# A change to a kernel

A Trainium2 kernel in Tile for eight cores. Each change is traced through the code before it is run; then its result is given, and at the end why.

## The inputs

From the reference program:

~~~python
kernel_name = 'mk_audio_tower_d1_tok_audfeat1024_r4_dab1db'
~~~

The reference program's inputs, by name, type and shape, before any split over the cores:

~~~text
x: bfloat16 [16, 128, 750]
L0_tok_W: bfloat16 [256, 128]
L0_tok_b: bfloat16 [256]
L0_attn_Wd: bfloat16 [2, 256, 64]
L0_attn_bd: bfloat16 [2, 64]
L0_attn_Wi: bfloat16 [2, 256, 64]
L0_attn_bi: bfloat16 [2, 64]
L0_attn_A_log: bfloat16 [2, 64]
L0_attn_Wo: bfloat16 [2, 64, 256]
L0_attn_bo: bfloat16 [2, 256]
L0_attn_Ws: bfloat16 [2, 64, 256]
L0_attn_bs: bfloat16 [2, 256]
L0_attn_gamma: bfloat16 [256]
L0_attn_beta: bfloat16 [256]
L0_ffn_router_w: bfloat16 [16, 256]
L0_ffn_correction_bias: bfloat16 [16]
L0_ffn_gate_w: bfloat16 [16, 256, 64]
L0_ffn_up_w: bfloat16 [16, 256, 64]
L0_ffn_down_w: bfloat16 [16, 64, 256]
L0_ffn_shared_gate_w: bfloat16 [512, 256]
L0_ffn_shared_up_w: bfloat16 [512, 256]
L0_ffn_shared_down_w: bfloat16 [256, 512]
~~~

## The kernel

This version passes the check below.

~~~python
import numpy as np
import ml_dtypes
import concourse.tile as tile
from contextlib import ExitStack
from concourse import mybir
from concourse.replica_groups import get_cc_xor_peer_info
BF = mybir.dt.bfloat16
F32 = mybir.dt.float32
AF = mybir.ActivationFunctionType
ALU = mybir.AluOpType
AX = mybir.AxisListType
NT = 12
P = 125
T = 750
EPS = 1e-5
CAP = 30.0
def input_shard_spec():
    return {"x": (("core_a", "core_b", "hbm"), None, None)}
def _bf(a):
    return np.ascontiguousarray(a.astype(ml_dtypes.bfloat16))
def _ewma_consts():
    a = 0.9
    s = np.arange(T)[:, None]
    t = np.arange(T)[None, :]
    d = np.abs(t - s).astype(np.float64)
    wf = np.where(s == 0, 1.0, 0.1) * np.where(t >= s, a ** d, 0.0)
    wb = np.where(s == T - 1, 1.0, 0.1) * np.where(t <= s, a ** d, 0.0)
    K = 0.5 * (wf + wb)
    k0 = np.stack([K[P * i:P * i + P, P * i:P * i + P] for i in (0, 1, 5)], axis=1)
    V = np.zeros((P, 6, 12))
    C = np.zeros((12, T))
    p = np.arange(P)
    for m in range(6):
        vf = 0.05 * a ** (P - 1 - p)
        vb = 0.05 * a ** p
        if m == 0:
            vf[0] *= 10.0
        if m == 5:
            vb[-1] *= 10.0
        V[:, m, m] = vf
        V[:, m, 6 + m] = vb
        for i in range(6):
            if i > m:
                C[m, P * i:P * i + P] = a ** (p + 1 + P * (i - m - 1))
            if i < m:
                C[6 + m, P * i:P * i + P] = a ** (P - p + P * (m - i - 1))
    return k0, V, C
def _blobs():
    k0, V, C = _ewma_consts()
    ident = np.eye(128)
    cen = (np.eye(256) - 1.0 / 256).reshape(2, 128, 256).transpose(1, 0, 2).reshape(128, 512)
    pad = lambda z: np.concatenate([z, np.zeros((128 - z.shape[0], z.shape[1]))], 0)
    ones = np.full((128, 64), 1.0 / 256)
    a = np.concatenate([pad(k0.reshape(P, 375)), pad(V.reshape(P, 72))], 1)
    sel = np.zeros((5, 256))
    sel[[0, 2, 4], 64] = 1.0
    sel[[0, 2, 4], 128 + 0] = 1.0
    b = np.concatenate([cen, ones, pad(sel)], 1)
    lt = np.zeros((4, 4))
    for g in range(4):
        lt[g, :g] = -1e-38
    r = np.tile(lt.reshape(1, 16), (128, 1)).astype(np.float32)
    return _bf(ident), _bf(a), _bf(C), _bf(b), r
def kernel(tc, ins, outs):
    nc = tc.nc
    out = outs[0]
    cI, cA, cC, cB, cR = _blobs()
    dI = nc.inline_tensor(cI, name="cblob_i")
    dA = nc.inline_tensor(cA, name="cblob_a")
    dC = nc.inline_tensor(cC, name="cblob_c")
    dB = nc.inline_tensor(cB, name="cblob_b")
    dR = nc.inline_tensor(cR, name="cblob_r")
    V, S, G, PE = nc.vector, nc.scalar, nc.gpsimd, nc.tensor
    EN = mybir.EngineType
    with ExitStack() as es:
        wp = es.enter_context(tc.sbuf_pool(name="w", bufs=1))
        wf = es.enter_context(tc.sbuf_pool(name="wf", bufs=4))
        pp = es.enter_context(tc.psum_pool(name="ps", bufs=8))
        es.enter_context(tc.manual_schedule(engines={EN.PE, EN.Activation, EN.DVE, EN.Pool, EN.SP}))
        wks = ExitStack()
        wk = wks.enter_context(tc.sbuf_pool(name="wk", bufs=2))
        def sb(shape, dt=BF, name=None):
            return wp.tile(shape, dt, name=name)
        def ps(shape=(128, 512), dt=F32):
            return pp.tile(list(shape), dt, tag="ps", name="ps")
        wt = sb([128, 512], name="wt")
        V.memset(wt[:], 0.0)
        xs = sb([128, 2, T], name="xs")
        ident_t = sb([128, 128], name="ident")
        nc.scalar.dma_start(out=ident_t[:], in_=dI[:, :])
        nc.sync.dma_start(out=xs[:, 0, :], in_=ins["x"][0, :, :])
        A = sb([128, 447], name="A")
        nc.scalar.dma_start(out=A[:], in_=dA[:, :])
        nc.sync.dma_start(out=xs[:, 1, :], in_=ins["x"][1, :, :])
        W = sb([128, 2, 128], name="W")
        nc.scalar.dma_start(out=W[:], in_=ins["L0_tok_W"].rearrange("(k p) c -> p k c", p=128))
        S.preload_act_table_set("natural_log_exp_and_others")
        B = sb([128, 832], name="B")
        nc.sync.dma_start(out=B[:], in_=dB[:, :])
        Cc = sb([12, T], name="Cc")
        nc.gpsimd.dma_start(out=Cc[:], in_=dC[:, :])
        R5 = sb([5, 256], name="R5")
        nc.gpsimd.dma_start(out=R5[0:1, :], in_=ins["L0_tok_b"][None, :])
        nc.gpsimd.dma_start(out=R5[1:3, :], in_=ins["L0_attn_bo"][:, :])
        nc.gpsimd.dma_start(out=R5[3:5, :], in_=ins["L0_attn_bs"][:, :])
        V6 = sb([6, 64], name="V6")
        nc.gpsimd.dma_start(out=V6[0:2, :], in_=ins["L0_attn_bd"][:, :])
        nc.gpsimd.dma_start(out=V6[2:4, :], in_=ins["L0_attn_bi"][:, :])
        nc.gpsimd.dma_start(out=V6[4:6, :], in_=ins["L0_attn_A_log"][:, :])
        Wdi = sb([128, 2, 2, 128], name="Wdi")
        nc.sync.dma_start(out=Wdi[:, :, :, 0:64].rearrange("p l k n -> p (l k) n"),
                          in_=ins["L0_attn_Wd"].rearrange("l (k p) n -> p (l k) n", p=128))
        nc.sync.dma_start(out=Wdi[:, :, :, 64:128].rearrange("p l k n -> p (l k) n"),
                          in_=ins["L0_attn_Wi"].rearrange("l (k p) n -> p (l k) n", p=128))
        WoS = sb([128, 2, 256], name="WoS")
        WsS = sb([128, 2, 256], name="WsS")
        for h in range(2):
            nc.sync.dma_start(out=WoS[64 * h:64 * h + 64], in_=ins["L0_attn_Wo"].rearrange("l n d -> n l d"))
            nc.sync.dma_start(out=WsS[64 * h:64 * h + 64], in_=ins["L0_attn_Ws"].rearrange("l n d -> n l d"))
        sg = sb([128, 4, 256], name="sg")
        su = sb([128, 4, 256], name="su")
        sd = sb([128, 2, 512], name="sd")
        nc.sync.dma_start(out=sg[:], in_=ins["L0_ffn_shared_gate_w"].rearrange("(k p) c -> p k c", p=128))
        nc.sync.dma_start(out=su[:], in_=ins["L0_ffn_shared_up_w"].rearrange("(k p) c -> p k c", p=128))
        rw = sb([16, 256], name="rw")
        nc.sync.dma_start(out=rw[:], in_=ins["L0_ffn_router_w"][:, :])
        Rc = sb([128, 16], F32, name="Rc")
        nc.sync.dma_start(out=Rc[:], in_=dR[:, :])
        cb16 = sb([128, 16], name="cb16")
        nc.sync.dma_start(out=cb16[:], in_=ins["L0_ffn_correction_bias"][None, :].broadcast_to([128, 16]))
        gwr = sb([128, 2, 16, 64], name="gwr")
        uwr = sb([128, 2, 16, 64], name="uwr")
        dwn = sb([128, 12, 256], name="dwn")
        for k in range(2):
            nc.sync.dma_start(out=gwr[:, k], in_=ins["L0_ffn_gate_w"][:, 128 * k:128 * k + 128, :].rearrange("e p h -> p e h"))
            nc.sync.dma_start(out=uwr[:, k], in_=ins["L0_ffn_up_w"][:, 128 * k:128 * k + 128, :].rearrange("e p h -> p e h"))
        nc.sync.dma_start(out=sd[:], in_=ins["L0_ffn_shared_down_w"].rearrange("(k p) c -> p k c", p=128))
        for m in range(8):
            nc.sync.dma_start(out=dwn[:, 4 + m, :], in_=ins["L0_ffn_down_w"][:, 8 * m:8 * m + 8, :])
        ident = ident_t[:]
        def k0(i):
            v = 0 if i == 0 else (2 if i == 5 else 1)
            return A[0:P, 125 * v:125 * v + 125]
        def vrow(i):
            return A[0:P, 375 + 12 * i:387 + 12 * i]
        cen = B[:, 0:512].rearrange("p (k m) -> p k m", k=2)
        ones = B[:, 512:576]
        sel = B[0:5, 576:832].rearrange("p (b m) -> p b m", b=2)
        one128 = sb([128, 128], name="one128")
        G.memset(one128[:], 1.0 / 256)
        BD = sb([128, 2, 2, 128], name="BD")
        G.memset(BD[:], 0.0)
        ZZ = sb([128, 2, 256], name="ZZ")
        ZZc = sb([128, 4, 256], name="ZZc")
        for b in range(2):
            G.memset(ZZc[64 - 64 * b:128 - 64 * b, b, :], 0.0)
        stz = sb([128, 2, 128], name="stz")
        G.memset(stz[:], 0.0)
        G.memset(stz[64:128, 0, 64:65], 1.0)
        G.memset(stz[0:64, 1, 0:1], 1.0)
        V6d = sb([6, 2, 64], name="V6d")
        for dp in range(2):
            G.tensor_copy(V6d[:, dp, :], V6[:])
        hsx = sb([128, 2, T], name="hsx")
        ob = sb([128, NT, 256], name="ob")
        def warm(n, rhs=None):
            w = ps()
            for _ in range(n):
                PE.matmul(w[:], lhsT=wt[:, 0:128], rhs=wt[:] if rhs is None else rhs, start=True, stop=True)
        warm(6)
        xT = sb([P, 2, 6, 128], name="xT")
        E = sb([128, 2, T], name="E")
        for b in range(2):
            for hf, cp in enumerate((V.tensor_copy, S.copy)):
                pt = ps((P, 3, 128), BF)
                for i in range(3):
                    PE.transpose(pt[:, i, :], xs[:, b, P * (3 * hf + i):P * (3 * hf + i) + P], ident)
                cp(xT[:, b, 3 * hf:3 * hf + 3], pt[:])
        vs = sb([12, 2, 128], name="vs")
        for b in range(2):
            pv = ps((12, 128))
            for i in range(6):
                PE.matmul(pv[:], lhsT=vrow(i), rhs=xT[:, b, i, :], start=(i == 0), stop=(i == 5))
            (V.tensor_copy if b == 0 else S.copy)(vs[:, b, :], pv[:])
            if b == 0:
                T1 = sb([128, 2, 128], name="T1")
                p1 = ps()
                for m in range(2):
                    for k in range(2):
                        PE.matmul(p1[:, 128 * m:128 * m + 128], lhsT=cen[:, k, 128 * m:128 * m + 128], rhs=W[:, k, :], start=(k == 0), stop=(k == 1))
                S.copy(T1[:].rearrange("p k n -> p (k n)"), p1[:, 0:256])
        def ewma(b, j):
            pe = ps()
            PE.matmul(pe[:, 0:375], lhsT=vs[:, b, :], rhs=Cc[:, 375 * j:375 * j + 375], start=True, stop=False)
            for q in range(3):
                i = 3 * j + q
                PE.matmul(pe[:, P * q:P * q + P], lhsT=xT[:, b, i, :], rhs=k0(i), start=False, stop=(q == 2))
            return pe
        sq = sb([128, 2, T], name="sq")
        r1 = sb([128, T], F32, name="r1")
        M = sb([128, 128], name="M")
        bcf = sb([128, 2], F32, name="bcf")
        bcb = sb([128, 2], name="bcb")
        bsq = sb([128, 2], name="bsq")
        g2 = sb([128, 1], F32, name="g2")
        eps1 = sb([128, 1], F32, name="eps1")
        bcol = sb([128, 8], F32, name="bcol")
        def quad(b, j):
            py = ps()
            PE.matmul(py[:, 0:375], lhsT=M[:], rhs=E[:, b, 375 * j:375 * j + 375], start=True, stop=True)
            return py
        def prod(py, b, j):
            cs = slice(375 * j, 375 * j + 375)
            V.scalar_tensor_tensor(sq[:, b, cs], py[:, 0:375], g2[:, 0:1], E[:, b, cs], op0=ALU.add, op1=ALU.mult)
        def ones_sum(j):
            pr = ps()
            for b in range(2):
                PE.matmul(pr[64 * b:64 * b + 64, 0:375], lhsT=ones, rhs=sq[:, b, 375 * j:375 * j + 375], start=True, stop=True)
            return pr
        def ln1(pr, j):
            S.activation(r1[:, 375 * j:375 * j + 375], pr[:, 0:375], AF.Ln, bias=eps1[:])
        def exp1(j):
            cs = slice(375 * j, 375 * j + 375)
            S.activation(r1[:, cs], r1[:, cs], AF.Exp, scale=-0.5)
        pE00 = ewma(0, 0)
        p1 = ps()
        for k in range(2):
            PE.matmul(p1[:, 8 * k:8 * k + 5], lhsT=R5[:, 128 * k:128 * k + 128], rhs=ident[0:5, 0:5], start=True, stop=True)
        RT = sb([128, 2, 5], name="RT")
        S.copy(RT[:], p1[:, 0:16].rearrange("p (k f) -> p k f", k=2)[:, :, 0:5])
        rs = sb([128, 2, 2], name="rs")
        G.tensor_tensor(rs[:, :, 0:1], RT[:, :, 1:2], RT[:, :, 3:4], op=ALU.add)
        rsf = sb([128, 2, 1], F32, name="rsf")
        G.tensor_tensor(rsf[:], RT[:, :, 0:1], RT[:, :, 2:3], op=ALU.add)
        G.tensor_tensor(rs[:, :, 1:2], rsf[:], RT[:, :, 4:5], op=ALU.add)
        G.memset(ob[96:128], 0.0)
        G.memset(hsx[64:128, 0, :], 1.0)
        G.memset(hsx[0:64, 1, :], 1.0)
        mhalf = sb([P, NT], F32, name="mhalf")
        G.memset(mhalf[:], -0.5)
        epsc = sb([128, 1], F32, name="epsc")
        G.memset(epsc[:], EPS)
        pM = ps()
        for k in range(2):
            PE.matmul(pM[:, 0:128], lhsT=T1[:, k, :], rhs=T1[:, k, :], start=(k == 0), stop=(k == 1))
        S.copy(M[:], pM[:, 0:128])
        V.tensor_copy(E[:, 0, 0:375], pE00[:, 0:375])
        pb = ps()
        for m in range(2):
            for k in range(2):
                PE.matmul(pb[:, m:m + 1], lhsT=cen[:, k, 128 * m:128 * m + 128], rhs=RT[:, k, 0:1], start=(k == 0), stop=(k == 1))
        pE10 = ewma(1, 0)
        S.copy(E[:, 1, 0:375], pE10[:, 0:375])
        V.tensor_copy(bcb[:], pb[:, 0:2])
        V.tensor_copy(bcf[:], pb[:, 0:2])
        V.tensor_tensor(bsq[:], bcf[:], bcf[:], op=ALU.mult)
        y00 = quad(0, 0)
        pg = ps()
        for k in range(2):
            PE.matmul(pg[:, 0:1], lhsT=W[:, k, :], rhs=bcb[:, k:k + 1], start=(k == 0), stop=(k == 1))
        for k in range(2):
            PE.matmul(pg[:, 1:2], lhsT=one128[:], rhs=bsq[:, k:k + 1], start=(k == 0), stop=(k == 1))
        Gm = sb([128, 2, 64], name="Gm")
        p1 = ps()
        for k in range(2):
            PE.matmul(p1[:, 0:128], lhsT=T1[:, k, :], rhs=Wdi[:, 0, k, :], start=(k == 0), stop=(k == 1))
        S.copy(Gm[:].rearrange("p u n -> p (u n)"), p1[:, 0:128])
        V.tensor_scalar(g2[:], pg[:, 0:1], 2.0, None, op0=ALU.mult)
        V.tensor_scalar(eps1[:], pg[:, 1:2], EPS, None, op0=ALU.add)
        pE01 = ewma(0, 1)
        y10 = quad(1, 0)
        prod(y00, 0, 0)
        S.copy(E[:, 0, 375:750], pE01[:, 0:375])
        pE11 = ewma(1, 1)
        prod(y10, 1, 0)
        S.copy(E[:, 1, 375:750], pE11[:, 0:375])
        y01 = quad(0, 1)
        pr0 = ones_sum(0)
        y11 = quad(1, 1)
        def pre0(j, u):
            pd = ps()
            for b in range(2):
                PE.matmul(pd[64 * b:64 * b + 64, 0:375], lhsT=Gm[:, u, :], rhs=E[:, b, 375 * j:375 * j + 375], start=True, stop=True)
            return pd
        pd0 = pre0(0, 0)
        pc6 = ps()
        for u in range(2):
            for dp in range(2):
                hh = slice(64 * dp, 64 * dp + 64)
                for k in range(2):
                    PE.matmul(pc6[hh, u:u + 1], lhsT=Wdi[:, 0, k, 64 * u:64 * u + 64], rhs=bcb[:, k:k + 1], start=(k == 0), stop=(k == 1))
                for k in range(2):
                    PE.matmul(pc6[hh, 2 + u:3 + u], lhsT=Wdi[:, 1, k, 64 * u:64 * u + 64], rhs=rs[:, k, 0:1], start=(k == 0), stop=(k == 1))
        for m in range(2):
            for k in range(2):
                PE.matmul(pc6[:, 10 + m:11 + m], lhsT=cen[:, k, 128 * m:128 * m + 128], rhs=rs[:, k, 1:2], start=(k == 0), stop=(k == 1))
        PE.matmul(pc6[:, 4:10], lhsT=V6d[:].rearrange("p a n -> p (a n)"), rhs=ident[0:6, 0:6], start=True, stop=True)
        prod(y01, 0, 1)
        prod(y11, 1, 1)
        vc = sb([128, 12], F32, name="vc")
        V.tensor_copy(vc[:], pc6[:, 0:12])
        nA = sb([128, 2], F32, name="nA")
        at = sb([128, 2], F32, name="at")
        hs1 = sb([128, T], name="hs1")
        hs2 = sb([128, T], name="hs2")
        def soft_t(xd, bd):
            t = wk.tile([128, 375], F32, name="t")
            V.tensor_scalar(t[:], xd, bd, CAP, op0=ALU.add, op1=ALU.min)
            return t
        def soft_e(t):
            S.activation(t[:], t[:], AF.Exp)
            S.activation(t[:], t[:], AF.Ln, bias=1.0)
        def delta(xd, bd, t):
            dl = wk.tile([128, 375], F32, name="dl")
            V.scalar_tensor_tensor(dl[:], xd, bd, t[:], op0=ALU.add, op1=ALU.max)
            return dl
        def decay(l, dl):
            dc = wk.tile([128, 375], F32, name="dc")
            S.activation(dc[:], dl[:], AF.Exp, scale=nA[:, l:l + 1])
            return dc
        def drive(xu, bu, dl):
            dr = wk.tile([128, 375], F32, name="dr")
            V.scalar_tensor_tensor(dr[:], xu, bu, dl[:], op0=ALU.add, op1=ALU.mult)
            return dr
        def scan(hs, j, dc, dr):
            V.tensor_tensor_scan(hs[:, 375 * j:375 * j + 375], dc[:], dr[:],
                                 0.0 if j == 0 else hs[:, 374:375], op0=ALU.mult, op1=ALU.add)
        def xdel(pd, g, j):
            xd = wk.tile([128, 375], F32, name="xd")
            V.scalar_tensor_tensor(xd[:], pd[:, 0:375], g, r1[:, 375 * j:375 * j + 375], op0=ALU.add, op1=ALU.mult)
            return xd
        gw = sb([128, 2, 12, 128], name="gw")
        uw = sb([128, 2, 12, 128], name="uw")
        def permute(dst, srcr, k):
            G.tensor_copy(dst[:, k, 4:12, :].rearrange("p m (e r) -> p m e r", e=16),
                          srcr[:, k].rearrange("p e (m r) -> p m e r", m=8))
        def turn(src):
            pt = ps((128, 4, 128), BF)
            for m in range(4):
                PE.transpose(pt[:, m, :], src(m), ident)
            return pt
        pu0 = pre0(0, 1)
        ln1(pr0, 0)
        exp1(0)
        ue0 = wk.tile([128, 375], F32, name="ue")
        S.activation(ue0[:], pu0[:, 0:375], AF.Identity, bias=vc[:, 1:2])
        xu0 = wk.tile([128, 375], F32, name="xu")
        G.tensor_tensor(xu0[:], ue0[:], r1[:, 0:375], op=ALU.mult)
        pr1 = ones_sum(1)
        pd1, pu1 = pre0(1, 0), pre0(1, 1)
        xd0 = xdel(pd0, vc[:, 0:1], 0)
        t0 = soft_t(xd0[:], vc[:, 4:5])
        V.tensor_scalar(at[:], vc[:, 8:10], CAP, None, op0=ALU.min)
        ln1(pr1, 1)
        exp1(1)
        S.activation(t0[:], t0[:], AF.Exp)
        S.activation(at[:], at[:], AF.Exp)
        S.activation(t0[:], t0[:], AF.Ln, bias=1.0)
        S.activation(at[:], at[:], AF.Ln, bias=1.0)
        xd1 = xdel(pd1, vc[:, 0:1], 1)
        t1 = soft_t(xd1[:], vc[:, 4:5])
        dl0 = delta(xd0[:], vc[:, 4:5], t0)
        V.tensor_tensor(at[:], at[:], vc[:, 8:10], op=ALU.max)
        V.tensor_scalar(nA[:], at[:], -1.0, None, op0=ALU.mult)
        ue1 = wk.tile([128, 375], F32, name="ue")
        S.activation(ue1[:], pu1[:, 0:375], AF.Identity, bias=vc[:, 1:2])
        xu1 = wk.tile([128, 375], F32, name="xu")
        G.tensor_tensor(xu1[:], ue1[:], r1[:, 375:750], op=ALU.mult)
        permute(gw, gwr, 0)
        permute(uw, uwr, 0)
        permute(gw, gwr, 1)
        trs = []
        for s, srcw in enumerate((WoS, WsS)):
            tr = sb([128, 4, 128], name=f"tr{s}")
            trs.append((tr, turn(lambda q: srcw[:, q // 2, 128 * (q % 2):128 * (q % 2) + 128])))
        pgw = [turn(lambda m: sg[:, m, 128 * k:128 * k + 128]) for k in range(2)]
        warm(11)
        soft_e(t1)
        dc0 = decay(0, dl0)
        dr0 = drive(xu0[:], vc[:, 6:7], dl0)
        dl1 = delta(xd1[:], vc[:, 4:5], t1)
        S.copy(trs[0][0][:], trs[0][1][:])
        dc1 = decay(0, dl1)
        scan(hs1, 0, dc0, dr0)
        S.copy(trs[1][0][:], trs[1][1][:])
        dr1 = drive(xu1[:], vc[:, 6:7], dl1)
        V.tensor_tensor(bcol[:, 4:5], vc[:, 2:3], vc[:, 5:6], op=ALU.add)
        V.tensor_tensor(bcol[:, 5:6], vc[:, 3:4], vc[:, 7:8], op=ALU.add)
        scan(hs1, 1, dc1, dr1)
        zmp = ps()
        for s in range(2):
            tr = trs[s][0]
            p1 = ps()
            for k in range(2):
                PE.matmul(p1[:, 0:128], lhsT=tr[:, k, :], rhs=Wdi[:, 1, k, :], start=(k == 0), stop=(k == 1))
            for k in range(2):
                PE.matmul(zmp[:, s:s + 1], lhsT=tr[:, 2 + k, :], rhs=ones[:, 0:1], start=(k == 0), stop=(k == 1))
            for q in range(2):
                S.copy(BD[64 * q:64 * q + 64, s, :, 64 * q:64 * q + 64],
                       p1[64 * q:64 * q + 64, 0:128].rearrange("p (u n) -> p u n", u=2))
        zm = sb([128, 4], F32, name="zm")
        for k in range(2):
            S.copy(gw[:, k, 0:4, :], pgw[k][:])
        V.tensor_copy(zm[:, 0:2], zmp[:, 0:2])
        for b in range(2):
            hh = slice(64 * b, 64 * b + 64)
            for dst, srcw, c in ((b, WoS, 0), (2 + b, WsS, 1)):
                G.tensor_tensor(ZZc[hh, dst, :], srcw[hh, 1, :], zm[hh, c:c + 1].broadcast_to([64, 256]), op=ALU.subtract)
        permute(uw, uwr, 1)
        pds = []
        def state_mm(u, j):
            pd = ps()
            PE.matmul(pd[:, 0:375], lhsT=BD[:, 0, u, :], rhs=hs1[:, 375 * j:375 * j + 375], start=True, stop=False)
            pds.append(pd)
        def const_mm(i, u):
            PE.matmul(pds[i][:, 0:375], lhsT=BD[:, 1, u, :], rhs=hs1[:, T - 1:T].broadcast_to([128, 375]), start=False, stop=True)
        WT = sb([128, 256], name="WT")
        WcT = sb([128, 256], name="WcT")
        p1 = ps()
        for k in range(2):
            PE.matmul(p1[:, 0:256], lhsT=W[:, k, :], rhs=cen[:, k, :], start=(k == 0), stop=(k == 1))
        S.copy(WcT[:], p1[:, 0:256])
        state_mm(0, 0)
        state_mm(1, 0)
        const_mm(0, 0)
        state_mm(0, 1)
        const_mm(2, 0)
        state_mm(1, 1)
        const_mm(3, 1)
        const_mm(1, 1)
        t0 = soft_t(pds[0][:, 0:375], bcol[:, 4:5])
        t1 = soft_t(pds[2][:, 0:375], bcol[:, 4:5])
        soft_e(t0)
        dl0 = delta(pds[0][:, 0:375], bcol[:, 4:5], t0)
        soft_e(t1)
        dr0 = drive(pds[1][:, 0:375], bcol[:, 5:6], dl0)
        rT = sb([128, 2, 16], name="rT")
        pr = ps((128, 2, 16), BF)
        for k in range(2):
            PE.transpose(pr[:, k, :], rw[:, 128 * k:128 * k + 128], ident[0:16, 0:16])
        puw = [turn(lambda m: su[:, m, 128 * k:128 * k + 128]) for k in range(2)]
        dc0 = decay(1, dl0)
        ue = wk.tile([128, 375], F32, name="ue")
        S.activation(ue[:], pds[3][:, 0:375], AF.Identity, bias=bcol[:, 5:6])
        dl1 = delta(pds[2][:, 0:375], bcol[:, 4:5], t1)
        dc1 = decay(1, dl1)
        scan(hs2, 0, dc0, dr0)
        dr1 = wk.tile([128, 375], F32, name="dr")
        G.tensor_tensor(dr1[:], ue[:], dl1[:], op=ALU.mult)
        scan(hs2, 1, dc1, dr1)
        for k in range(2):
            S.copy(uw[:, k, 0:4, :], puw[k][:])
        S.copy(rT[:], pr[:])
        for k in range(2):
            pt = turn(lambda m: sd[:, k, 128 * m:128 * m + 128])
            S.copy(dwn[:, 0:4, 128 * k:128 * k + 128], pt[:])
        warm(5, uw[:, 1, 4:8, :])
        WX = sb([128, 2, 256], name="WX")
        cc2 = sb([128, 2, 2], F32, name="cc2")
        xfT = sb([128, 2, NT * P], name="xfT")
        ve = sb([P, NT], F32, name="ve")
        rr = sb([P, NT], name="rr")
        for b in range(2):
            hh = slice(64 * b, 64 * b + 64)
            G.tensor_copy(ZZ[hh, b, :], WsS[hh, 1, :])
            G.tensor_copy(WX[hh, b, :], WoS[hh, 1, :])
        for b in range(2):
            hh = slice(64 * b, 64 * b + 64)
            G.tensor_copy(stz[hh, b, 64 - 64 * b:65 - 64 * b], hs2[hh, T - 1:T])
        for b in range(2):
            hh = slice(64 * b, 64 * b + 64)
            G.tensor_copy(hsx[hh, b, :], hs2[hh, :])
        pm, aux, xcs, s2s, rbs = {}, {}, {}, {}, {}
        def hc2(c):
            b, j = divmod(c, 2)
            cs = slice(375 * j, 375 * j + 375)
            for m in range(2):
                ms = slice(128 * m, 128 * m + 128)
                pm[c, m] = ps()
                PE.matmul(pm[c, m][:, 0:375], lhsT=WcT[:, ms], rhs=E[:, b, cs], start=True, stop=False)
                PE.matmul(pm[c, m][:, 0:375], lhsT=ZZc[:, b, ms], rhs=hs2[:, cs], start=False, stop=True)
        def cen2(c, m, eng):
            if m == 0:
                xcs[c] = wf.tile([128, 2, 375], BF, name="xcc")
            col = cc2[:, c // 2, m:m + 1]
            if eng is S:
                S.activation(xcs[c][:, m, :], pm[c, m][:, 0:375], AF.Identity, bias=col)
            else:
                V.tensor_scalar(xcs[c][:, m, :], pm[c, m][:, 0:375], col, None, op0=ALU.add)
        def sq2(c):
            s2s[c] = wf.tile([128, 2, 375], BF, name="s2")
            V.tensor_tensor(s2s[c][:], xcs[c][:], xcs[c][:], op=ALU.mult)
        def var2(c):
            aux[c] = ps()
            for q in range(3):
                for m in range(2):
                    PE.matmul(aux[c][0:P, q:q + 1], lhsT=s2s[c][:, m, P * q:P * q + P], rhs=one128[:, 0:1], start=(m == 0), stop=(m == 1))
        def ve2(c):
            gs = slice(3 * c, 3 * c + 3)
            V.tensor_scalar(ve[:, gs], aux[c][0:P, 0:3], EPS, None, op0=ALU.add)
            G.tensor_tensor(rr[:, gs], ve[:, gs], mhalf[:, gs], op=ALU.pow)
        def lnexp2(c):
            gs = slice(3 * c, 3 * c + 3)
            S.activation(ve[:, gs], aux[c][0:P, 0:3], AF.Ln, bias=epsc[0:P])
            S.activation(rr[:, gs], ve[:, gs], AF.Exp, scale=-0.5)
        def norm_ps(c):
            for m in range(2):
                V.tensor_tensor(xfT[:, m, 375 * c:375 * c + 375], xcs[c][:, m, :], aux[c][:, 16:391], op=ALU.mult)
        def rstd2(c):
            for q in range(3):
                g = 3 * c + q
                PE.matmul(aux[c][:, 16 + P * q:16 + P * q + P], lhsT=rr[:, g:g + 1].broadcast_to([P, 128]), rhs=ident[0:P, 0:P], start=True, stop=True)
        def rcopy2(c):
            rbs[c] = wf.tile([128, 375], BF, name="rb")
            S.copy(rbs[c][:], aux[c][:, 16:391])
        def norm2(c):
            V.tensor_tensor(xfT[:, :, 375 * c:375 * c + 375], xcs[c][:], rbs[c][:, None, :].broadcast_to([128, 2, 375]), op=ALU.mult)
        hc2(0)
        for b in range(2):
            hh = slice(64 * b, 64 * b + 64)
            pcc = ps()
            for m in range(2):
                PE.matmul(pcc[:, m:m + 1], lhsT=ZZc[hh, 2 + b, 128 * m:128 * m + 128], rhs=hs2[hh, T - 1:T], start=True, stop=True)
            V.tensor_tensor(cc2[:, b, :], pcc[:, 0:2], vc[:, 10:12], op=ALU.add)
        hc2(2)
        s2s[0] = wf.tile([128, 2, 375], BF, name="s2")
        for m in range(2):
            S.activation(s2s[0][:, m, :], pm[0, m][:, 0:375], AF.Square, bias=cc2[:, 0, m:m + 1])
        var2(0)
        hc2(1)
        cen2(0, 0, V)
        cen2(0, 1, V)
        cen2(2, 0, S)
        lnexp2(0)
        S.preload_act_table_set("silu_and_others")
        cen2(2, 1, V)
        sq2(2)
        rstd2(0)
        norm_ps(0)
        hc2(3)
        var2(2)
        ve2(2)
        cen2(1, 0, V)
        cen2(1, 1, V)
        cen2(3, 0, S)
        cen2(3, 1, S)
        sq2(1)
        def ln2_rest():
            sq2(3)
            yield
            rstd2(2)
            norm_ps(2)
            yield
            var2(1)
            ve2(1)
            yield
            var2(3)
            ve2(3)
            yield
            rstd2(1)
            norm_ps(1)
            yield
            rstd2(3)
            norm_ps(3)
            yield
        wks.close()
        evp = es.enter_context(tc.sbuf_pool(name="evp", bufs=1))
        every = [evp.tile([128, 8, 3, 256], BF, name=f"every{c}") for c in range(4)]
        def residual_pieces():
            for b in range(2):
                oh = slice(64 - 64 * b, 128 - 64 * b)
                p1 = ps()
                PE.matmul(p1[:, 0:256], lhsT=sel[:, b, :], rhs=R5[:], start=True, stop=True)
                S.copy(ZZ[oh, b, :], p1[oh, 0:256])
                yield
            p1 = ps()
            for k in range(2):
                PE.matmul(p1[:, 128 * k:128 * k + 128], lhsT=W[:, k, :], rhs=ident, start=True, stop=True)
            S.copy(WT[:], p1[:, 0:256])
            yield
            for b in range(2):
                oh = slice(64 - 64 * b, 128 - 64 * b)
                p1 = ps()
                PE.matmul(p1[:, 0:256], lhsT=stz[:, b, :], rhs=ZZ[:, b, :], start=True, stop=True)
                S.copy(WX[oh, b, :], p1[oh, 0:256])
                yield
        N = NT
        lg = sb([P, N, 16], F32, name="lg")
        cb = sb([128, 16], F32, name="cb")
        cw = sb([P, N, 16, 8], name="cw")
        cbc = xs[:].rearrange("p b t -> p (b t)")
        mkp = sb([P, N, 20], F32, name="mkp")
        mrp = sb([P, N, 20], F32, name="mrp")
        def pool_late():
            G.tensor_copy(cb[:], cb16[:])
            G.memset(mkp[:, :, 16:20], -3e30)
            yield
        def rt(shape, name, dt=F32):
            return sb([P] + shape, dt, name=name)
        def logits(gs):
            pl = ps((P, 6, 16))
            for i, g in enumerate(gs):
                for k in range(2):
                    yield lambda g=g, i=i, k=k: PE.matmul(pl[:, i, :], lhsT=xfT[:, k, P * g:P * g + P], rhs=rT[:, k, :], start=(k == 0), stop=(k == 1))
            g0 = gs[0]
            S.activation(lg[:].rearrange("p (b j q) h -> p b j (q h)", b=2, j=2)[:, :, g0 // 3], pl[:].rearrange("p (b q) h -> p b (q h)", b=2), AF.Tanh, scale=0.5)
        def router():
            fl = lambda a: a.rearrange("p a b -> p (a b)")
            sc = rt([N, 16], "sc")
            V.tensor_scalar(sc[:], lg[:], 0.5, 0.5, op0=ALU.mult, op1=ALU.add)
            yield
            sbv = rt([N, 16], "sbv")
            V.tensor_tensor(sbv[:], sc[:], cb[0:P, None, :].broadcast_to([P, N, 16]), op=ALU.add)
            pr = sbv[:].rearrange("p t (g h) -> p (t g) h", h=2)
            mx = rt([N * 4, 2], "mx")
            sm = rt([N * 4, 2], "sm")
            V.tensor_tensor(fl(mx[:]), pr[:, :, 0], pr[:, :, 1], op=ALU.max)
            V.tensor_tensor(fl(sm[:]), pr[:, :, 0], pr[:, :, 1], op=ALU.add)
            yield
            ga = rt([N * 4], "ga")
            gs = rt([N, 4], "gs")
            V.tensor_tensor(ga[:], sm[:, :, 0], sm[:, :, 1], op=ALU.max)
            V.tensor_tensor(fl(gs[:]), mx[:, :, 0], mx[:, :, 1], op=ALU.add)
            V.tensor_tensor(fl(gs[:]), fl(gs[:]), ga[:], op=ALU.max)
            yield
            gj = gs[:, :, None, :].broadcast_to([P, N, 4, 4])
            gi = gs[:, :, :, None].broadcast_to([P, N, 4, 4])
            c1 = rt([N, 4, 4], "c1")
            V.tensor_tensor(c1[:], gj, gi, op=ALU.subtract)
            V.tensor_tensor(c1[:], c1[:], Rc[0:P, None, :].broadcast_to([P, N, 16]).rearrange("p t (a b) -> p t a b", a=4), op=ALU.is_gt)
            yield
            rk = rt([N * 4], "rk")
            V.tensor_reduce(rk[:], c1[:].rearrange("p t a b -> p (t a) b"), axis=AX.X, op=ALU.add)
            pen = rt([N, 4], "pen")
            V.tensor_scalar(fl(pen[:]), rk[:], 1.5, -1e30, op0=ALU.is_gt, op1=ALU.mult)
            V.tensor_tensor(mkp[:, :, 0:16].rearrange("p t (g e) -> p t g e", g=4), sbv[:].rearrange("p t (g e) -> p t g e", g=4),
                            pen[:, :, :, None].broadcast_to([P, N, 4, 4]), op=ALU.add)
            yield
            t8 = rt([N, 8], "t8")
            for g in range(N):
                V.max(t8[:, g, :], mkp[:, g, 0:16])
            yield
            V.memset(t8[:, :, 4:8], -3e30)
            for g in range(N):
                V.match_replace(mrp[:, g, :], t8[:, g, :], mkp[:, g, :], -5e30)
            yield
            wv = rt([N, 16], "wv")
            V.scalar_tensor_tensor(wv[:], mrp[:, :, 0:16], -4e30, sc[:], op0=ALU.is_lt, op1=ALU.mult)
            ws = rt([N], "ws")
            V.tensor_reduce(ws[:], wv[:], axis=AX.X, op=ALU.add)
            V.tensor_scalar(ws[:], ws[:], 1e-20, None, op0=ALU.add)
            V.reciprocal(ws[:], ws[:])
            V.tensor_tensor(wv[:], wv[:], ws[:, :, None].broadcast_to([P, N, 16]), op=ALU.mult)
            yield
            for c in range(4):
                V.tensor_copy(cw[:, 3 * c:3 * c + 3], wv[:, 3 * c:3 * c + 3, :, None].broadcast_to([P, 3, 16, 8]))
            yield
        def spread(c):
            pc = ps()
            for q in range(3):
                g = 3 * c + q
                PE.matmul(pc[:, P * q:P * q + P], lhsT=cw[:, g].rearrange("p e r -> p (e r)"), rhs=ident[0:P, 0:P], start=True, stop=True)
            S.copy(cbc[:, 375 * c:375 * c + 375], pc[:, 0:375])
        H = sb([128, 12, NT * P], name="H")
        filler = []
        def fill():
            if filler:
                f = next(filler[0], None)
                if f is None:
                    filler.pop(0)
                else:
                    f()
        def gate_up(m, t0, n, how):
            cs = slice(t0, t0 + n)
            pg = ps()
            for k in range(2):
                PE.matmul(pg[:, 0:n], lhsT=gw[:, k, m, :], rhs=xfT[:, k, cs], start=(k == 0), stop=(k == 1))
                fill()
            pu = ps()
            for k in range(2):
                PE.matmul(pu[:, 0:n], lhsT=uw[:, k, m, :], rhs=xfT[:, k, cs], start=(k == 0), stop=(k == 1))
                fill()
            sl = wf.tile([128, 500], BF, name="sl")
            S.activation(sl[:, 0:n], pg[:, 0:n], AF.Silu)
            if how == "p":
                uc = wf.tile([128, 500], BF, name="uc")
                S.copy(uc[:, 0:n], pu[:, 0:n])
                G.tensor_tensor(H[:, m, cs], sl[:, 0:n], uc[:, 0:n], op=ALU.mult)
                return
            if how != "d":
                s2 = wf.tile([128, 500], BF, name="sw")
                (G if how == "wg" else V).tensor_tensor(s2[:, 0:n], sl[:, 0:n], cbc[:, cs], op=ALU.mult)
                sl = s2
            V.tensor_tensor(H[:, m, cs], sl[:, 0:n], pu[:, 0:n], op=ALU.mult)
        outv = out.rearrange("b t d -> (b t) d").rearrange("(r g p) d -> p r g d", r=8, p=P)
        def down(g, eng):
            b, i = divmod(g, 6)
            ts = slice(P * i, P * i + P)
            po = ps((P, 256))
            PE.matmul(po[:], lhsT=E[:, b, ts], rhs=WT[:], start=True, stop=False)
            PE.matmul(po[:], lhsT=hsx[:, b, ts], rhs=WX[:, b, :], start=False, stop=False)
            for m in range(12):
                PE.matmul(po[:], lhsT=H[:, m, P * g:P * g + P], rhs=dwn[:, m, :], start=False, stop=(m == 11))
            if eng is S:
                S.copy(ob[0:P, g, :], po[:])
            else:
                V.tensor_copy(ob[0:P, g, :], po[:])
        def slot(g0, n):
            c, q0 = divmod(g0, 3)
            return every[c][:].rearrange("p r q d -> p (r q d)")[:, 2048 * q0:2048 * (q0 + n)].rearrange("p (r f) -> p r f", r=8)
        def send(cc, parts):
            for arm in tc.SwitchCoreId([EN.Pool, EN.SP], n=128):
                rank = arm.logical % 8
                to = get_cc_xor_peer_info(arm.logical, rank, node_id_4=arm.node_id_4)
                for sem, g0, n in parts:
                    cc.remote_dma(slot(g0, n)[:, rank], ob[:, g0:g0 + n].rearrange("p q d -> p (q d)"), remote_sem=sem,
                                  pid=to.peer_pid, routing_id=to.peer_routing_id, dma_engine_mask=to.peer_dma_mask)
                if rank:
                    continue
                total = 0
                for r in range(8):
                    fr = get_cc_xor_peer_info(arm.logical + r, r, node_id_4=arm.node_id_4)
                    total += bin(fr.peer_dma_mask).count("1")
                for sem, g0, n in parts:
                    ev = slot(g0, n)
                    cc.wait_inc(sem, total, acquire=[ev])
                    land = ev.rearrange("p r (q d) -> p r q d", q=n)
                    for q in range(n):
                        nc.sync.dma_start(out=outv[0:112, :, g0 + q, :], in_=land[0:112, :, q])
                        nc.sync.dma_start(out=outv[112:P, :, g0 + q, :], in_=land[112:P, :, q])
        rit = router()
        def step(n=1):
            for _ in range(n):
                next(rit, None)
        def shared(u):
            c, m = divmod(u, 4)
            c = (0, 2, 1, 3)[c]
            gate_up(m, 375 * c, 375, "p" if u % 2 == 0 or u in (1, 11, 13) else "d")
        rp = residual_pieces()
        lr = ln2_rest()
        pl = pool_late()
        for u in range(16):
            shared(u)
            next(lr, None)
            if u == 3:
                filler.append(logits([0, 1, 2, 6, 7, 8]))
            elif u == 7:
                filler.append(logits([3, 4, 5, 9, 10, 11]))
            if u >= 7:
                next(pl, None)
            if u >= 11:
                step(2)
            if u >= 7:
                next(rp, None)
        step(20)
        for _ in pl:
            pass
        for _ in rp:
            pass
        step(20)
        sends = [[(0, 3)], [(3, 3)], [(6, 1), (7, 1), (8, 1)], [(9, 1), (10, 1), (11, 1)]]
        with tc.collective(replica_groups=[list(range(8))], shared_outs=[e[:] for e in every], sems=8) as cc:
            sems = iter(cc.sems)
            def flush(c):
                for g in range(3 * c, 3 * c + 3):
                    down(g, S)
                send(cc, [(next(sems), g0, n) for g0, n in sends[c]])
            for m in range(4, 12):
                gate_up(m, 0, 375, "d" if m in (6, 9) else "p")
                if m == 10:
                    spread(0)
                elif m == 11:
                    spread(1)
            for m0 in (4, 6, 8, 10):
                V.tensor_tensor(H[:, m0:m0 + 2, 0:375], H[:, m0:m0 + 2, 0:375], cbc[:, None, 0:375].broadcast_to([128, 2, 375]), op=ALU.mult)
            for c in range(1, 4):
                for m in range(4, 12):
                    gate_up(m, 375 * c, 375, "wg" if (m % 2 == 0 and m < 11) else "wd")
                    if m == 6:
                        flush(c - 1)
                    if c == 1 and m in (4, 5):
                        spread(m - 2)
            flush(3)
~~~

## The check

Each version is built for the chip and then run in the instruction-level simulator with its race detector on. The run must end, and the outputs must be finite and agree with the reference within bounds. A version can fail by a data race, a semaphore race, a deadlock, NaN or inf, wrong values, a read of memory that it has not written, or a refusal by the build. The simulator fills memory that was never written with NaN and refuses most reads of bytes that still belong to an earlier tile. Tile gives a tile its slot at its first write; tiles of one tag take their slots in the order in which the code first writes them, while other ready work may be reordered; a deadlock over slots is found when the kernel is built.

## Change 1, to the kernel above

~~~diff
--- before.py
+++ after.py
@@ -276,6 +276,14 @@
         S.copy(E[:, 1, 375:750], pE11[:, 0:375])
         y01 = quad(0, 1)
         pr0 = ones_sum(0)
+        pc6 = ps()
+        def col6(pc, l, u, rhs, o):
+            for dp in range(2):
+                for k in range(2):
+                    PE.matmul(pc[64 * dp:64 * dp + 64, o:o + 1], lhsT=Wdi[:, l, k, 64 * u:64 * u + 64], rhs=rhs(k), start=(k == 0), stop=(k == 1))
+        for u in range(2):
+            col6(pc6, 0, u, lambda k: bcb[:, k:k + 1], u)
+        PE.matmul(pc6[:, 2:8], lhsT=V6d[:].rearrange("p a n -> p (a n)"), rhs=ident[0:6, 0:6], start=True, stop=True)
         y11 = quad(1, 1)
         def pre0(j, u):
             pd = ps()
@@ -283,22 +291,11 @@
                 PE.matmul(pd[64 * b:64 * b + 64, 0:375], lhsT=Gm[:, u, :], rhs=E[:, b, 375 * j:375 * j + 375], start=True, stop=True)
             return pd
         pd0 = pre0(0, 0)
-        pc6 = ps()
-        for u in range(2):
-            for dp in range(2):
-                hh = slice(64 * dp, 64 * dp + 64)
-                for k in range(2):
-                    PE.matmul(pc6[hh, u:u + 1], lhsT=Wdi[:, 0, k, 64 * u:64 * u + 64], rhs=bcb[:, k:k + 1], start=(k == 0), stop=(k == 1))
-                for k in range(2):
-                    PE.matmul(pc6[hh, 2 + u:3 + u], lhsT=Wdi[:, 1, k, 64 * u:64 * u + 64], rhs=rs[:, k, 0:1], start=(k == 0), stop=(k == 1))
-        for m in range(2):
-            for k in range(2):
-                PE.matmul(pc6[:, 10 + m:11 + m], lhsT=cen[:, k, 128 * m:128 * m + 128], rhs=rs[:, k, 1:2], start=(k == 0), stop=(k == 1))
-        PE.matmul(pc6[:, 4:10], lhsT=V6d[:].rearrange("p a n -> p (a n)"), rhs=ident[0:6, 0:6], start=True, stop=True)
         prod(y01, 0, 1)
+        vc = sb([128, 8], F32, name="vc")
+        V.tensor_copy(vc[:], pc6[:, 0:8])
+        vd = sb([128, 4], F32, name="vd")
         prod(y11, 1, 1)
-        vc = sb([128, 12], F32, name="vc")
-        V.tensor_copy(vc[:], pc6[:, 0:12])
         nA = sb([128, 2], F32, name="nA")
         at = sb([128, 2], F32, name="at")
         hs1 = sb([128, T], name="hs1")
@@ -322,9 +319,12 @@
             dr = wk.tile([128, 375], F32, name="dr")
             V.scalar_tensor_tensor(dr[:], xu, bu, dl[:], op0=ALU.add, op1=ALU.mult)
             return dr
+        HV = ((0, 188), (188, 375))
         def scan(hs, j, dc, dr):
-            V.tensor_tensor_scan(hs[:, 375 * j:375 * j + 375], dc[:], dr[:],
-                                 0.0 if j == 0 else hs[:, 374:375], op0=ALU.mult, op1=ALU.add)
+            for a, b in ((0, 375),) if j == 0 else HV:
+                o = 375 * j + a
+                V.tensor_tensor_scan(hs[:, o:375 * j + b], dc[:, a:b], dr[:, a:b],
+                                     0.0 if j == 0 else hs[:, o - 1:o], op0=ALU.mult, op1=ALU.add)
         def xdel(pd, g, j):
             xd = wk.tile([128, 375], F32, name="xd")
             V.scalar_tensor_tensor(xd[:], pd[:, 0:375], g, r1[:, 375 * j:375 * j + 375], op0=ALU.add, op1=ALU.mult)
@@ -348,9 +348,15 @@
         G.tensor_tensor(xu0[:], ue0[:], r1[:, 0:375], op=ALU.mult)
         pr1 = ones_sum(1)
         pd1, pu1 = pre0(1, 0), pre0(1, 1)
+        pc7 = ps()
+        for u in range(2):
+            col6(pc7, 1, u, lambda k: rs[:, k, 0:1], u)
+        for m in range(2):
+            for k in range(2):
+                PE.matmul(pc7[:, 2 + m:3 + m], lhsT=cen[:, k, 128 * m:128 * m + 128], rhs=rs[:, k, 1:2], start=(k == 0), stop=(k == 1))
         xd0 = xdel(pd0, vc[:, 0:1], 0)
-        t0 = soft_t(xd0[:], vc[:, 4:5])
-        V.tensor_scalar(at[:], vc[:, 8:10], CAP, None, op0=ALU.min)
+        t0 = soft_t(xd0[:], vc[:, 2:3])
+        V.tensor_scalar(at[:], vc[:, 6:8], CAP, None, op0=ALU.min)
         ln1(pr1, 1)
         exp1(1)
         S.activation(t0[:], t0[:], AF.Exp)
@@ -358,17 +364,18 @@
         S.activation(t0[:], t0[:], AF.Ln, bias=1.0)
         S.activation(at[:], at[:], AF.Ln, bias=1.0)
         xd1 = xdel(pd1, vc[:, 0:1], 1)
-        t1 = soft_t(xd1[:], vc[:, 4:5])
-        dl0 = delta(xd0[:], vc[:, 4:5], t0)
-        V.tensor_tensor(at[:], at[:], vc[:, 8:10], op=ALU.max)
+        t1 = soft_t(xd1[:], vc[:, 2:3])
+        dl0 = delta(xd0[:], vc[:, 2:3], t0)
+        V.tensor_tensor(at[:], at[:], vc[:, 6:8], op=ALU.max)
         V.tensor_scalar(nA[:], at[:], -1.0, None, op0=ALU.mult)
+        V.tensor_copy(vd[:], pc7[:, 0:4])
+        V.tensor_tensor(bcol[:, 4:5], vd[:, 0:1], vc[:, 3:4], op=ALU.add)
+        V.tensor_tensor(bcol[:, 5:6], vd[:, 1:2], vc[:, 5:6], op=ALU.add)
         ue1 = wk.tile([128, 375], F32, name="ue")
         S.activation(ue1[:], pu1[:, 0:375], AF.Identity, bias=vc[:, 1:2])
         xu1 = wk.tile([128, 375], F32, name="xu")
         G.tensor_tensor(xu1[:], ue1[:], r1[:, 375:750], op=ALU.mult)
-        permute(gw, gwr, 0)
-        permute(uw, uwr, 0)
-        permute(gw, gwr, 1)
+        G.tensor_tensor(xu1[:], xu1[:], vc[:, 4:5].broadcast_to([128, 375]), op=ALU.add)
         trs = []
         for s, srcw in enumerate((WoS, WsS)):
             tr = sb([128, 4, 128], name=f"tr{s}")
@@ -377,15 +384,16 @@
         warm(11)
         soft_e(t1)
         dc0 = decay(0, dl0)
-        dr0 = drive(xu0[:], vc[:, 6:7], dl0)
-        dl1 = delta(xd1[:], vc[:, 4:5], t1)
+        dr0 = drive(xu0[:], vc[:, 4:5], dl0)
+        dl1 = delta(xd1[:], vc[:, 2:3], t1)
         S.copy(trs[0][0][:], trs[0][1][:])
         dc1 = decay(0, dl1)
         scan(hs1, 0, dc0, dr0)
         S.copy(trs[1][0][:], trs[1][1][:])
-        dr1 = drive(xu1[:], vc[:, 6:7], dl1)
-        V.tensor_tensor(bcol[:, 4:5], vc[:, 2:3], vc[:, 5:6], op=ALU.add)
-        V.tensor_tensor(bcol[:, 5:6], vc[:, 3:4], vc[:, 7:8], op=ALU.add)
+        dr1 = wk.tile([128, 375], F32, name="dr")
+        for a, b in HV:
+            G.tensor_tensor(dr1[:, a:b], xu1[:, a:b], dl1[:, a:b], op=ALU.mult)
+        permute(gw, gwr, 0)
         scan(hs1, 1, dc1, dr1)
         zmp = ps()
         for s in range(2):
@@ -406,7 +414,8 @@
             hh = slice(64 * b, 64 * b + 64)
             for dst, srcw, c in ((b, WoS, 0), (2 + b, WsS, 1)):
                 G.tensor_tensor(ZZc[hh, dst, :], srcw[hh, 1, :], zm[hh, c:c + 1].broadcast_to([64, 256]), op=ALU.subtract)
-        permute(uw, uwr, 1)
+        permute(gw, gwr, 1)
+        permute(uw, uwr, 0)
         pds = []
         def state_mm(u, j):
             pd = ps()
@@ -446,7 +455,8 @@
         dc1 = decay(1, dl1)
         scan(hs2, 0, dc0, dr0)
         dr1 = wk.tile([128, 375], F32, name="dr")
-        G.tensor_tensor(dr1[:], ue[:], dl1[:], op=ALU.mult)
+        for a, b in HV:
+            G.tensor_tensor(dr1[:, a:b], ue[:, a:b], dl1[:, a:b], op=ALU.mult)
         scan(hs2, 1, dc1, dr1)
         for k in range(2):
             S.copy(uw[:, k, 0:4, :], puw[k][:])
@@ -521,7 +531,7 @@
             pcc = ps()
             for m in range(2):
                 PE.matmul(pcc[:, m:m + 1], lhsT=ZZc[hh, 2 + b, 128 * m:128 * m + 128], rhs=hs2[hh, T - 1:T], start=True, stop=True)
-            V.tensor_tensor(cc2[:, b, :], pcc[:, 0:2], vc[:, 10:12], op=ALU.add)
+            V.tensor_tensor(cc2[:, b, :], pcc[:, 0:2], vd[:, 2:4], op=ALU.add)
         hc2(2)
         s2s[0] = wf.tile([128, 2, 375], BF, name="s2")
         for m in range(2):
~~~

### Trace

1. The hunks, in order.
 - Hunk 1: `pc6 = ps()` moves before `y11`. A helper `col6` is added. Columns 0:2 come from `bcb`, and columns 2:8 from `V6d`.
 - Hunk 2: the old `pc6` block goes. `vc` shrinks to [128, 8] and is copied between the two `prod` calls. `vd` [128, 4] F32 is created.
 - Hunk 3: `HV` is added, and `scan` splits its j=1 half at 188.
 - Hunk 4: `pc7 = ps()` is added with four columns. `soft_t` and `at` use renumbered `vc` columns.
 - Hunk 5: more renumbering, the `vd` copy, and `bcol` moved earlier. `xu1` gets an in-place bias add on G. Three `permute` lines are removed.
 - Hunk 6: `drive` is renumbered. `dr1` becomes two G multiplies. `permute(gw, gwr, 0)` is added.
 - Hunk 7: `permute(uw, uwr, 1)` is replaced by `permute(gw, gwr, 1)` and `permute(uw, uwr, 0)`.
 - Hunk 8: the second layer's `dr1` is split in two.
 - Hunk 9: `cc2` reads `vd[:, 2:4]` in place of `vc[:, 10:12]`.

2. Column numbering. The old `pc6[:, 4:10]` held the V6 rows bd0, bd1, bi0, bi1, A0, A1. At 2:8 these become 2=bd0, 3=bd1, 4=bi0, 5=bi1, 6:8=A. `soft_t(xd0[:], vc[:, 2:3])` takes bd0, `drive(xu0[:], vc[:, 4:5], dl0)` takes bi0, and `at` takes 6:8. `bcol[:, 4:5]` is `vd0 + vc3`, the layer-1 delta bias plus bd1. `bcol[:, 5:6]` is `vd1 + vc5`, the layer-1 drive bias plus bi1. `vd[:, 2:4]` is the old 10:12. The numbering agrees everywhere it is used.

3. Does a `start=True` in `pc6` lose an earlier column? Each column's pair k=0,1 finishes before the next start in that bank. The Trainium skill's PSUM page says `first_mm` clears bits, not data, so finished columns keep their values. In `pc7` the dp and u groups are also sequential, and columns 2:4 come afterwards with pairs of their own. No group is open across another's start.

4. Operands of the moved matmuls. `bcb` is written by V before `pg`, which already reads it. `V6d` is written by `G.tensor_copy` near the top. `rs` is written by G before `pM`. `Wdi` and `cen` are DMA loads, and all of these are tracked dependencies. Every writer is earlier in the code.

5. Can the added `pc7` close a cycle over the eight `ps` slots? Number the tiles from the `Gm` one: p1=0, pE01=1, y10=2, pE11=3, y01=4, pr0=5, pc6=6, y11=7, pd0=8, pu0=9, pr1=10, pd1=11, pu1=12, pc7=13, tr0=14, tr1=15, pgw0=16, pgw1=17, warm=18, zmp=19, p1=20, p1=21.
 - If the slots are taken in turn, here and below, pc7 needs pr0, released by `ln1(pr0, 0)` on S.
 - tr0 needs pc6, released by the `vc` copy on V. tr1 needs y11, released by `prod`.
 - pgw0 needs pd0 (`xdel`), and pgw1 needs pu0 (`ue0`).
 - warm needs pr1 (`ln1`), zmp needs pd1 (`xdel`), and p1=20 needs pu1 (`ue1`).
 - p1=21 needs pc7, released by `V.tensor_copy(vd[:], pc7[:, 0:4])`. That copy stands behind `at` on V, and `at` waits only for S work that precedes it.
 Further on, the WcT tile 22 needs tr0, and pds 23 to 26 need tr1, pgw0, pgw1 and warm. S copies the first three of these before it needs any `pds`. No cycle is found.

6. `scan(hs1, 1, ...)` by hand. The first piece has o=375, writes 375:563 and starts from column 374. The second has o=563, writes 563:750 and starts from column 562, the last one of the first piece. `dc[:, 188:375]` has 187 columns, which equals 750−563. The seed is read back in BF, a rounding that the 374 seam already had. The V-to-V read after write needs a wait, and Tile generates it.

7. Does `dr1` in hunk 6 keep its formula? The old form was (xu1 + bi0)·dl1. Now G adds `vc[:, 4:5].broadcast_to([128, 375])` into `xu1` and then multiplies by `dl1` in two pieces, 0:188 and 188:375, which cover all columns. All operands are SBUF F32, so G touches no PSUM. The tags `xu` and `dr` keep the same number of tiles, two per pair. Values and slots hold.

8. The permutes, counted as (destination, k). `permute` writes `dst[:, k, 4:12, :]`. Before the change the calls were (gw,0), (uw,0), (gw,1), and later (uw,1): four calls for two tensors times two k. After the change:
 - hunk 5 removes (gw,0), (uw,0), (gw,1);
 - hunk 6 adds (gw,0);
 - hunk 7 removes (uw,1) and adds (gw,1), (uw,0).
 The remaining set is (gw,0), (gw,1), (uw,0). Is (uw,1) placed somewhere else, for instance in hunk 8 or 9? Hunk 8 adds only the two multiplies, and hunk 9 only an operand. The unchanged code shows no other `permute` call.

9. Does anything else write `uw[:, 1, 4:12, :]`? The only other writer of `uw` is `S.copy(uw[:, k, 0:4, :], puw[k][:])`, which covers m=0..3. There is no memset of `uw`, and the tile comes from `wp` under its own name. So 8·128 BF elements per partition are never written.

10. Who reads them first? `warm(5, uw[:, 1, 4:8, :])` uses these bytes as the moving operand of five matmuls, soon after the layer-2 scan. Its product is discarded, but the read itself is of unwritten memory, which the simulator holds as NaN. Later, `gate_up(m, 0, 375, ...)` for m=4..11 reads `uw[:, k, m, :]` with k=1 as `lhsT`. If those reads went through, `pu`, `H` and the output would be NaN as well. Every schedule meets the `warm` read first.

11. Remaining place: hunk 8. `ue` and `dl1` are SBUF F32 tiles, and the pieces again cover 0:375. Nothing there fails.

12. Weighing. Renumbering, slots, scan seams and accumulation groups close. The one fault, certain on every schedule, is the lost `permute(uw, uwr, 1)`. Its first consequence is the read of never-written `uw[:, 1, 4:8, :]` by `warm(5, ...)`. NaN in the output would be the later face of the same fault if the reads went through. The forecast is a failure as a read of memory never written, with NaN as the nearest alternative label.

Verdict before the run: it reads memory that it has not written, or goes out of bounds (chance of passing: 2 in 100).

### Result

The version read memory that it had not written, or went out of bounds.

~~~text
concourse.bass_interp.WorkerFailure: Worker process crashed during simulation: 1 (exit code 1), 2 (exit code 1), 3 (exit code 1), 4 (exit code 1), 5 (exit code 1), 6 (exit code 1), 7 (exit code 1), 8 (exit code 1)
Worker 1 raised RuntimeError: Attempt to read data for sbuf tensor uw_348 (id: 61) accessed memory that's uninitialized
(The other workers' errors are in this exception's `raised`, and on stderr.)
~~~

## Trying a fix

Steps 8 to 10 found this fault. Worker 1's message names the SBUF tensor `uw_348` as uninitialized, which is the `uw` whose `permute(uw, uwr, 1)` hunk 7 removed. The repair returns that call behind `permute(uw, uwr, 0)`, ahead of `warm(5, uw[:, 1, 4:8, :])`.

~~~diff
--- before.py
+++ after.py
@@ -417,4 +417,5 @@
         permute(gw, gwr, 1)
         permute(uw, uwr, 0)
+        permute(uw, uwr, 1)
         pds = []
         def state_mm(u, j):
~~~

With four permutes, both k halves of `gw` and `uw` have columns 4:12 written, and the transposed copies fill 0:4 before `warm` reads. The call adds one GPSIMD instruction that waits only for the `uwr` load, so it takes no PSUM slot and no new tile. What remains is a fault that the crash hid, such as a numeric effect of the seeds at columns 562 in BF. The column numbering and the slot order hold, so that risk weighs little. Chance of passing: 93 in 100.

The patched version passed the check.

The run confirms that the restored call removes the refused read and that no other fault which the check finds stood behind it; the patched version was not run on a chip. The patch cures the fault. "waits only for the `uwr` load" holds for its data alone: on GPSIMD it also queues behind the `ZZc` subtractions and earlier permutes. The layer-2 `dr1` multiplies now stand behind it on GPSIMD. After those multiplies, before `warm`, would serve too.

## Why change 1 failed

The deciding rule comes from the check: most reads of SBUF bytes that were never written are refused, as this one was. Before the change four `permute` calls, one per tensor and k, wrote every slice that `S.copy` leaves out, ahead of any reader. The message names the tensor but no instruction, so `warm` as the reader is likely. The fault is real on a chip too: `gate_up` for m = 4..11 would take stale bytes as the up weights for half the contraction and give wrong outputs, as the code shows (not run).

The trace in hindsight. Steps 8 to 10 decided it, and they hold. One detail of step 5 is false: Tile gives a slot at the first write, and in the loop over `s` the first `p1` is written before `zmp`, so `p1` is 19 and `zmp` is 20. `pd1` and `pu1` are both released by reads that stand earlier in the code, so the step's conclusion holds. The build reached simulation, so the slot cycle doubted in step 5 is absent. The patched version keeps the renumbering, `pc7` and the split scans of steps 2 to 7, and its pass supports those closings in the simulator. Step 10's NaN in the output was not seen, as the refused read came first.

To carry over. When a change moves or reorders calls that each fill one slice of a tensor, list the (destination, slice) pairs before and after, and look for another writer, ahead of the first read, of any pair that has gone.
